# A change to a kernel

A Trainium2 kernel in raw Bass. Each change is traced through the code before it is run; then its result is given, and at the end why.

## The inputs

The reference program's inputs, by name, type and shape:

~~~text
x: float32 [64, 32, 256]
ctx_1024: float32 [64, 257, 256]
mask_Bx1xSxS2_bf0: bool [64, 1, 32, 257]
L0_xattn_q_w: float32 [256, 256]
L0_xattn_q_b: float32 [256]
L0_xattn_k_w: float32 [256, 256]
L0_xattn_k_b: float32 [256]
L0_xattn_v_w: float32 [256, 256]
L0_xattn_v_b: float32 [256]
L0_xattn_o_w: float32 [256, 256]
L0_xattn_o_b: float32 [256]
L0_attn_Wq: float32 [256, 256]
L0_attn_bq: float32 [256]
L0_attn_Wk: float32 [256, 256]
L0_attn_bk: float32 [256]
L0_attn_Wv: float32 [256, 256]
L0_attn_bv: float32 [256]
L0_attn_Wo: float32 [256, 256]
L0_attn_bo: float32 [256]
L0_ffn_weight: float8_e4m3fn [256, 256]
L0_ffn_weight_scale: float32 []
L0_ffn_bias: float32 [256]
L1_xattn_w_q: float32 [256, 256]
L1_xattn_b_q: float32 [256]
L1_xattn_w_k: float32 [256, 256]
L1_xattn_b_k: float32 [256]
L1_xattn_w_v: float32 [256, 256]
L1_xattn_b_v: float32 [256]
L1_xattn_w_o: float32 [256, 256]
L1_xattn_b_o: float32 [256]
L1_attn_gate_w1: float32 [256, 64]
L1_attn_gate_b1: float32 [64]
L1_attn_gate_w2: float32 [64, 32]
L1_attn_gate_b2: float32 [32]
L1_attn_U_w: float32 [256, 32]
L1_attn_V_w: float32 [256, 32]
L1_attn_conv_w: float32 [256, 3]
L1_attn_out_w: float32 [32, 256]
L1_attn_out_b: float32 [256]
L1_ffn_router_w: float32 [256, 8]
L1_ffn_router_b: float32 [8]
L1_ffn_sw1: float32 [256, 512]
L1_ffn_sb1: float32 [512]
L1_ffn_sw2: float32 [512, 256]
L1_ffn_sb2: float32 [256]
L1_ffn_rw1: float32 [8, 256, 512]
L1_ffn_rb1: float32 [8, 512]
L1_ffn_rw2: float32 [8, 512, 256]
L1_ffn_rb2: float32 [8, 256]
~~~

## The kernel

This version passes the check below. Parts that the changes do not touch are left out, as marked.

~~~python
from contextlib import ExitStack
import numpy as np
import concourse.bass as bass
from concourse import mybir
F32 = mybir.dt.float32
F32R = mybir.dt.float32r
BF16 = mybir.dt.bfloat16
I32 = mybir.dt.int32
U8 = mybir.dt.uint8
FP8 = mybir.dt.float8e4
ALU = mybir.AluOpType
ACT = mybir.ActivationFunctionType
AX = mybir.AxisListType
B, S, D = 64, 32, 256
SK = 257
SP = SK + SK % 2
P = 128
NT = B * S // P
BT = P // S
H, DH = 16, 16
G = H // BT
DO = DH + 1
L = BT
LAST = 32
KC = D // P
U = 4
R, GH = 32, 64
E, HID = 8, 512
HM = HID // P
TG = 4
TOP = 2
SLOTS = (TOP * B * S + E * (P - 1)) // P
# ... lines 33 to 36 left out
def build(nc, a):
    with ExitStack() as ctx:
        def sb(name, shape, dt=F32):
            return ctx.enter_context(nc.sbuf_tensor(name, shape, dt))
        def sem(name):
            return ctx.enter_context(nc.semaphore(name))
        x1_weights = ctx.enter_context(ExitStack())
        def x1_sb(name, shape, dt=F32):
            return x1_weights.enter_context(nc.sbuf_tensor(name, shape, dt, side="right"))
        class Scratch(ExitStack):
            def __call__(self, name, shape, dt=F32):
                return self.enter_context(nc.sbuf_tensor(name, shape, dt))
        psum = ctx.enter_context(nc.psum_tensor("psum", [P, 8, 512], F32))
# ... lines 50 to 53 left out
        ident = sb("ident", [P, P])
# ... lines 55 to 65 left out
        def hold(eng, semaphore, count):
            if eng not in passed:
                passed[eng] = sem(f"passed_{len(passed)}")
            eng.wait_ge(semaphore, count)
            eng.sem_inc(passed[eng], 1)
        def link(dve, ins, n=1):
            ins.then_inc(chain, 1)
# ... lines 73 to 84 left out
        def pool_rstd(pool, stats, count, g):
# ... lines 86 to 90 left out
            own = slice(g * U, (g + 1) * U)
# ... lines 92 to 124 left out
        def dve_rstd(dve, n):
# ... lines 126 to 132 left out
            ins = nc.vector.tensor_tensor(r, r, s, ALU.mult)
            ins.then_inc(rstd_ready, 1)
# ... lines 135 to 154 left out
        for name, cross in (("xattn0", True), ("attn0", False)):
            c = Small(name, cross)
            c.weights_loaded, c.bias_product = sem(f"{name}_weights_loaded"), sem(f"{name}_bias_product")
            c.bias_ready, c.qk_bias_loaded = sem(f"{name}_bias_ready"), sem(f"{name}_qk_bias_loaded")
            c.ctx_loaded = [sem(f"{name}_ctx_loaded{u}") for u in range(U if cross else 0)]
# ... lines 160 to 172 left out
        def small_tensor(pe):
            def bias_product(c):
                pe.wait_ge(c.weights_loaded, 16 * 4)
# ... lines 176 to 179 left out
            def step(n, live):
# ... lines 181 to 188 left out
                if live(3):
                    t, u = n(3)
                    pe.wait_ge(sm["pT_ready"], t + 1)
# ... lines 192 to 198 left out
                    mm.then_inc(sm["pv_done"], 1)
# ... lines 200 to 211 left out
                if live(0):
                    t, u = n(0)
                    c = layer(t)
                    kv = sm_cT if c.cross else sm_xT
                    pe.wait_ge(c.weights_loaded, 16 * 4)
# ... lines 217 to 219 left out
                    if c.cross:
                        pe.wait_ge(c.ctx_loaded[u], 16 // U * (t - u) + 16)
# ... lines 222 to 227 left out
                    nc.tensor.matmul(psum[:, QK + t % 2, :], bias_pick[:], c.b_parts[:], start=False, stop=True,
                                     skip_group_check=True).then_inc(sm["qk_done"], 1)
                if live(0):
                    t, u = n(0)
                    c = layer(t)
                    kv = sm_cT if c.cross else sm_xT
# ... lines 234 to 262 left out
        def small_scalar(act):
            nc.scalar.preload_act_table(ACT.Exp)
            act.wait_ge(sm_zeroed, 2)
            def step(n, live):
# ... lines 267 to 275 left out
                if live(0):
# ... lines 277 to 280 left out
                    nc.scalar.activation(sm_xT[:, u, :, :].rearrange("p k s -> p (k s)"), psum[:, XT, 0:D],
                                         ACT.Copy).then_inc(sm["xT_ready"], 1)
                if live(1):
                    t, u = n(1)
                    act.wait_ge(sm["v_done"], t + 1)
                    if t >= U:
                        act.wait_ge(sm["pv_done"], t - U + 1)
                    nc.scalar.activation(sm_v[:, u, :, 0:DH], psum[:, V, 0:D].rearrange("p (h d) -> p h d", d=DH),
                                         ACT.Copy).then_inc(sm["v_ready"], 1)
                if live(4):
                    t, u = n(4)
                    act.wait_ge(sm["oT_done"], t + 1)
                    if t >= U:
                        act.wait_ge(sm["out_done"], t - U + 1)
                    nc.scalar.activation(sm_oT[:, u, :, :].rearrange("p k s -> p (k s)"), psum[:, OUT, 0:D],
                                         ACT.Copy).then_inc(sm["oT_ready"], 1)
                if live(2):
# ... lines 298 to 303 stand in the diff
        def small_vector(dve):
            def bias(c):
                dve.wait_ge(c.bias_product, 1)
                dve.wait_ge(c.weights_loaded, 16 * 4)
                nc.vector.tensor_tensor(c.b_o[:], psum[:, OUT, 0:D], c.b_o[:], ALU.add).then_inc(c.bias_ready, 1)
            bias(smalls[0])
            dve.wait_ge(sm_zeroed, 2)
            heads = lambda v: v.rearrange("p (h d) -> p h d", d=DH)
            def step(n, live):
                if live(4):
                    t, u = n(4)
                    dve.wait_ge(sm["rinv_ready"], t + 1)
                    if t >= U:
                        dve.wait_ge(sm["oT_done"], t - U + 1)
                    nc.vector.tensor_tensor(heads(sm_o[:, u, :]), psum[:, O, 0:H * DO].rearrange("p (h d) -> p h d", d=DO)[:, :, 0:DH],
                                            sm_rinv[:, u, :].unsqueeze(2).broadcast_to([P, H, DH]), ALU.mult).then_inc(sm["o_ready"], 1)
# ... lines 320 to 336 left out
                if live(2):
                    t, u = n(2)
                    dve.wait_ge(sm["scores_done"], t + 1)
                    nc.vector.tensor_reduce(sm_max[:, u, :], psum[:, SC + t % 2, :].rearrange("p (h s) -> p h s", s=S), AX.X,
                                            ALU.max).then_inc(sm["max_ready"], 1)
                if live(3):
                    t, u = n(3)
                    dve.wait_ge(sm["pv_done"], t + 1)
                    nc.vector.reciprocal(sm_rinv[:, u, :], psum[:, O, DH:H * DO:DO]).then_inc(sm["rinv_ready"], 1)
# ... lines 346 to 354 left out
                if live(2):
                    t, u = n(2)
                    dve.wait_ge(sm["max_ready"], t + 1)
                    nc.vector.tensor_tensor(sm_p[:, u, :].rearrange("p (h s) -> p h s", s=S),
                                            psum[:, SC + t % 2, :].rearrange("p (h s) -> p h s", s=S),
                                            sm_max[:, u, :].unsqueeze(2).broadcast_to([P, H, S]), ALU.subtract).then_inc(sm["shifted"], 1)
# ... lines 361 to 381 left out
                if live(2):
                    t, u = n(2)
                    dve.wait_ge(sm["exp_ready"], t + 1)
                    if t >= U:
                        dve.wait_ge(sm["pv_done"], t - U + 1)
                    nc.vector.transpose(sm_pT[:, u, :], sm_p[:, u, :]).then_inc(sm["pT_ready"], 1)
# ... lines 388 to 400 left out
        def small_bias(pool, c):
            def split(ins):
                ins.then_inc(sm["bias_split"], 1)
# ... lines 404 to 406 left out
            low = slice(2 * S, P)
# ... lines 408 to 414 left out
        def small_pool(pool):
# ... lines 416 to 419 left out
            for t in range(len(smalls) * NT):
# ... lines 421 to 425 left out
                if t == 8:
                    small_bias(pool, smalls[1])
                if t >= 10 and t % U == 2 and (t - 10) // U < NT // U + 2:
                    g = (t - 10) // U
# ... lines 430 to 435 stand in the diff
        f8_bits = sb("f8_bits", [P, KC * D], U8)
        f8_w = sb("f8_w", [P, KC, D], BF16)
        f8 = {s: sem(f"ffn0_{s}") for s in (
            "weights_loaded", "w_ready", "norm_ready", "amax_ready", "scale_ready", "inv_ready", "scaled", "exponent_ready",
# ... lines 440 to 444 left out
        def ffn_weights(dve):
            dve.wait_ge(f8["weights_loaded"], 16 * 3)
# ... lines 447 to 474 left out
        def ffn_outputs(dve, i):
# ... lines 476 to 478 left out
                dve.wait_ge(f8["out_done"], U * i + 2 * (u // 2 + 1))
                dve.wait_ge(f8["x_biased"], t + 1)
                nc.vector.scalar_tensor_tensor(out=x[:, t, :], in0=fed(u), scalar=f8_total[:, i % 2, u:u + 1],
                                               in1=x[:, t, :], op0=ALU.mult, op1=ALU.add).then_inc(f8["x_updated"], 1)
# ... lines 483 to 489 stand in the diff
                if i > 0:
                    ffn_magic(dve, i)
                    ffn_outputs(dve, i - 1)
                if i + 1 < ROUNDS:
                    ffn_scales(dve, i + 1)
                for u in range(U):
                    dve.wait_ge(f8["added"], U * i + u + 1)
                    nc.vector.tensor_tensor(f8_q[:, u, :], f8_xn[:, i % 2, u, :], f8_magic[:, u, :], ALU.subtract).then_inc(f8["q_ready"], 1)
# ... lines 498 to 517 left out
        def ffn_tensor(pe, i):
# ... lines 519 to 528 left out
            for v in range(PAIRS):
# ... lines 530 to 532 left out
                for u in range(2 * v, 2 * v + 2):
                    for k in range(KC):
                        mm = nc.tensor.matmul(fed(u), f8_qT[:, u, k, :], f8_w[:, k, :], start=(k == 0), stop=(k == KC - 1),
                                              skip_group_check=True)
# ... lines 537 to 543 left out
        def ffn_scalar(act):
            def scale(i):
                act.wait_ge(f8["inv_ready"], i + 1)
                for u in range(U):
                    v = f8_xn[:, i % 2, u, :]
# ... lines 549 to 554 stand in the diff
                if i > 0:
                    queries_normalise(act, i - 1)
                for v in range(PAIRS):
                    act.wait_ge(f8["qT_done"], U * i + 2 * v + 2)
                    if i > 0:
                        act.wait_ge(f8["out_done"], U * (i - 1) + 2 * v + 2)
                    nc.scalar.activation(f8_qT[:, 2 * v:2 * v + 2, :, :].rearrange("p u k s -> p (u k s)"),
                                         psum[:, v, :].bitcast(BF16)[:, 0:2 * D], ACT.Copy).then_inc(f8["qT_ready"], 2)
# ... lines 563 to 574 left out
        x1_wq = x1_sb("x1_wq", [P, KC, D])
        x1_wk = x1_sb("x1_wk", [P, KC, D])
        x1_wv = x1_sb("x1_wv", [P, KC, D])
        x1_wo = x1_sb("x1_wo", [P, KC, D])
        x1_bq = x1_sb("x1_bq", [P, KC])
# ... lines 580 to 605 stand in the diff
                    pe.wait_ge(x1["xT_ready"], PAIRS * (i - 1) + v + 1)
                for n in range(2):
                    for k in range(KC):
                        mm = nc.tensor.transpose(psum[:, 4 + v, (n * KC + k) * P:(n * KC + k + 1) * P],
                                                 x1_xn[:, 2 * v + n, k * P:(k + 1) * P], ident[:])
                mm.then_inc(x1["xT_done"], 1)
            pe.wait_ge(x1["xT_ready"], PAIRS * (i + 1))
# ... lines 613 to 621 left out
        def queries_normalise(act, i):
            group_ready(act, "xattn1", i)
            if i > 0:
                act.wait_ge(x1["xT_done"], PAIRS * i)
# ... lines 626 to 629 left out
        def queries_scalar(act, i):
            if i > 0:
                act.wait_ge(x1["q_done"], KC * i)
            for v in range(PAIRS):
                act.wait_ge(x1["xT_done"], PAIRS * i + v + 1)
                nc.scalar.activation(x1_xT[:, :, v * 2 * P:(v + 1) * 2 * P].rearrange("p k (u s) -> p k u s", u=2),
                                     psum[:, 4 + v, :].rearrange("p (u k s) -> p k u s", u=2, k=KC), ACT.Copy).then_inc(x1["xT_ready"], 1)
# ... lines 637 to 640 left out
        def context_high(act, t, par, k):
            act.wait_ge(x1["ctx_loaded"], 16 * (t + 1))
            nc.scalar.activation(x1_cs[par][0][:, k, :], x1_ctx[:, k, :], ACT.Copy).then_inc(x1["ctx_high"], 1)
        def mask(act, t, par):
            act.wait_ge(x1["mask_loaded"], 16 * (t + 1))
# ... lines 646 to 654 stand in the diff
        def kv_bank(n):
            return psum[:, n % 2, :]
        def place(kind, b=0):
            return next(n for n, (k, bb, _) in enumerate(PIECES) if (k, bb) == (kind, b))
        def kv_count(n, t):
            return len(PIECES) // 2 * (t + 1) + n // 2 - (LEAD // 2 - 1)
        def kv_free(eng, n, t):
            eng.wait_ge(x1[f"kv{n % 2}_free"], kv_count(n, t))
        def kv_done(eng, n, t):
            eng.wait_ge(x1[f"kv{n % 2}_done"], kv_count(n, t))
        def kv_taken(eng, n, t):
            eng.wait_ge(x1[f"kv{n % 2}_free"], kv_count(n, t) + 1)
# ... lines 667 to 677 left out
        def exact(out, pairs, first, last, **kw):
            for n, (v, w) in enumerate(pairs):
                mm = nc.tensor.matmul(out, v, w, start=(first and n == 0), stop=(last and n == len(pairs) - 1), **kw)
            return mm
        def parts(v, w):
# ... lines 683 to 690 stand in the diff
            kind, b, whose = PIECES[n]
            kv_free(pe, n, t)
            if kind == "none" or not there:
                pe.sem_inc(x1[f"kv{n % 2}_done"], 1)
                pe.sem_inc(x1[f"kv{n % 2}_free"], 1)
                return
            ct = x1_cs[(par + 1) % 2 if whose == 1 else par]
# ... lines 698 to 708 stand in the diff
                               k == 0, k == KC - 1)
            elif kind == "v":
                for c0 in range(2):
                    cols = slice(b * SP + c0 * P, b * SP + (c0 + 1) * P)
                    for k in range(KC):
# ... lines 714 to 720 stand in the diff
                    mm = nc.tensor.matmul(out[:, 0:D], x1_oT[:, k * P:(k + 1) * P], x1_wo[:, k, :],
                                          start=(k == 0), stop=(k == KC - 1))
            mm.then_inc(x1[f"kv{n % 2}_done"], 1)
        def x1_tensor(pe):
            pe.wait_ge(f8["x_updated"], NT)
            def piece(n, t, par, there):
                x1_piece(pe, n, t, par, there)
            def scores(t, par, b):
                for m in range(KC):
                    kv_taken(pe, place(f"k{m}", b), t - (b == 0))
                if b == 0:
                    pe.wait_ge(x1["q_spread"], t + 1)
                if not (isinstance(t, int) and t + b == 0):
                    pe.wait_ge(x1["max_ready"], J * t + G * b)
                for m in range(KC):
                    for rg in range(G):
                        rows = slice(32 * rg, 32 * rg + 32)
# ... lines 738 to 740 left out
            def turn(t, b, c):
# ... lines 742 to 744 left out
                pe.wait_ge(x1["exp_ready"], J * t + G * b + CB * (c + 1))
                if not (isinstance(n, int) and n == 0):
                    pe.wait_ge(x1["pT_ready"], n)
# ... lines 748 to 751 left out
                mm.then_inc(x1["pT_done"], 1)
            def values(t, b, c):
                pe.wait_ge(x1["pT_ready"], 2 * BT * t + 2 * b + c + 1)
                if c == 0:
                    kv_taken(pe, place("v", b), t - (b == 0))
                    if b == 0 and not (isinstance(t, int) and t == 0):
                        pe.wait_ge(x1["heads_ready"], t)
                for r in range(CB):
                    rg = CB * c + r
                    n = column(b, rg)
                    for k in range(2):
                        for j in range(L):
                            mm = nc.tensor.matmul(psum[S * j:S * (j + 1), 7, n * DH:(n + 1) * DH], x1_pT[:, c, r, k, j * S:(j + 1) * S],
                                                  x1_v[:, b % 2, k, (j * G + rg) * DH:(j * G + rg + 1) * DH],
                                                  start=(b == 0 and rg == 0 and k == 0), stop=False, skip_group_check=True)
# ... lines 767 to 775 stand in the diff
                for b in range(BT):
                    if own:
                        scores(t, par, b)
                    if b == 0:
                        piece(0, t, par, before)
                        if before:
                            values(t - 1, BT - 1, 1)
                    elif own:
                        values(t, b - 1, 1)
                    here = own if b < BT - 1 else after
                    k = place("k0", (b + 1) % BT)
                    piece(k, t, par, here)
                    if b == 0 and before:
                        last_key(t)
                    piece(k + 1, t, par, here)
                    if own:
                        turn(t, b, 0)
# ... lines 793 to 807 stand in the diff
                nc.scalar.activation(x1_v[:, b % 2, :, :].rearrange("p c n -> p (c n)"), kv_bank(n),
                                     ACT.Copy).then_inc(x1[f"kv{n % 2}_free"], 1)
            take_values(place("v", 0), -1)
            def tile(t, par, before, own, after):
                for b in range(BT):
# ... lines 813 to 824 stand in the diff
                            nc.scalar.activation(x1_p[:, n, :], x1_s[:, rg, :], ACT.Exp, bias=x1_nmax[:, par, n:n + 1], scale=-1.0,
                                                 accum_out=x1_sum[:, par, n:n + 1]).then_inc(x1["exp_ready"], 1)
                    if after and b in (0, 1):
                        context_high(act, t + 1, 1 - par, b)
                    if after and b == 2:
                        mask(act, t + 1, 1 - par)
                    if own if b < BT - 1 else after:
                        take_values(place("v", (b + 1) % BT), t)
            x1_tiles(act, tile)
        def x1_vector(dve):
            def take_keys(b, t):
                for m in range(KC):
                    n = place(f"k{m}", b)
                    kv_done(dve, n, t)
                    nc.vector.tensor_scalar(x1_k[:, b % 2, m, :], kv_bank(n)[:, 0:SP], x1_bk[:, m:m + 1], None,
                                            ALU.add).then_inc(x1[f"kv{n % 2}_free"], 1)
            take_keys(0, -1)
            def tile(t, par, before, own, after):
                for b in range(BT):
                    if own:
                        if b == 0:
                            dve.wait_ge(x1["mask_ready"], 1 + t + 1)
                        hold(dve, x1["scores_done"], BT * t + b + 1)
                        for rg in range(G):
# ... lines 849 to 851 left out
                            nc.vector.tensor_tensor_reduce(out=x1_s[:, rg, :], in0=psum[:, 2 + rg, 0:SK], in1=x1_mask[par][:, b, :], scale=1.0,
                                                           scalar=-2 * MASKED, op0=ALU.add, op1=ALU.min,
                                                           accum_out=x1_nmax[:, par, n:n + 1]).then_inc(x1["max_ready"], 1)
                    if b == 0 and before:
                        dve.wait_ge(x1["exp_ready"], J * t)
                        nmax, rinv = x1_nmax[:, 1 - par, :], x1_rinv[:]
                        nc.vector.tensor_scalar(x1_void[:], nmax, 1e10, 0.0, ALU.mult, ALU.mult)
                        nc.vector.reciprocal(rinv, x1_sum[:, 1 - par, :]).then_inc(x1["rinv_ready"], 1)
                        dve.wait_ge(x1["rinv_ready"], 2 * t - 1)
                        nc.vector.tensor_tensor(rinv, rinv, x1_void[:], ALU.add).then_inc(x1["rinv_ready"], 1)
                    if own if b < BT - 1 else after:
                        take_keys((b + 1) % BT, t)
                    if b == 0 and before:
                        dve.wait_ge(x1["rinv_ready"], 2 * t)
                        dve.wait_ge(x1["last_done"], t)
                        nc.vector.tensor_tensor(x1_o[:].rearrange("p (n d) -> p n d", d=DH),
                                                psum[:, 7, 0:D].rearrange("p (n d) -> p n d", d=DH),
                                                x1_rinv[:].unsqueeze(2).broadcast_to([P, J, DH]), ALU.mult).then_inc(x1["heads_ready"], 1)
                    for c in range(2):
                        if b == 1 and c == 1 and before:
# ... lines 872 to 875 left out
                            nc.vector.tensor_tensor(row, kv_bank(n)[:, 0:D], row, ALU.add).then_inc(x1[f"kv{n % 2}_free"], 1)
# ... lines 877 to 879 left out
                        dve.wait_ge(x1["pT_done"], n + 1)
                        if not (isinstance(n, int) and n < 2):
                            dve.wait_ge(x1["pv_done"], n - 1)
                        nc.vector.tensor_copy(x1_pT[:, c].rearrange("p r k s -> p (r k s)"), psum[:, 6, :]).then_inc(x1["pT_ready"], 1)
                    if b == 0 and before:
                        dve.wait_ge(x1["heads_ready"], t)
                        nc.vector.transpose(x1_oT[:], x1_o[:]).then_inc(x1["oT_ready"], 1)
                    if b == BT - 1 and before:
                        n = place("out")
                        hold(dve, x1[f"kv{n % 2}_free"], kv_count(n, t) + 1)
                        nc.vector.bn_stats(bn_out[:, bass.ds(t - 1, 1), :].rearrange("p o c -> p (o c)"),
                                           x[:, bass.ds(t - 1, 1), :].rearrange("p o c -> p (o c)")).then_inc(x1["stats_ready"], 1)
# ... lines 892 to 898 stand in the diff
                nc.gpsimd.tensor_tensor(low[:], w[:], high[:].bitcast(F32), ALU.subtract).then_inc(x1["w_split"], 1)
        def x1_context(eng, t, par):
            high, low = x1_cs[par]
            eng.wait_ge(x1["ctx_high"], KC * (t + 1))
            eng.tensor_tensor(low[:], x1_ctx[:], high[:].bitcast(F32), ALU.subtract).then_inc(x1["ctx_split"], 1)
        def x1_queries(pool, t, par):
            if isinstance(t, int) and t == 0:
                pool.wait_ge(x1["q_ready"], KC)
            for half in range(2):
                for m in range(KC):
                    ins = nc.gpsimd.tensor_tensor(x1_qs[:, par, m, :, half * S:(half + 1) * S],
# ... lines 910 to 917 stand in the diff
            def tile(t, par, before, own, after):
                if after:
                    if before:
                        pool.wait_ge(x1["scores_done"], BT * t + 1)
                    x1_context(pool, t + 1, 1 - par)
                    x1_queries(pool, t + 1, 1 - par)
# ... lines 924 to 939 stand in the diff
        mx_b1 = sb("mx_b1", [GH, 1])
        mx_w2 = sb("mx_w2", [GH, R])
        mx_b2 = sb("mx_b2", [GH + R, 1])
        mx_conv = sb("mx_conv", [P, KC, 3])
# ... lines 944 to 946 left out
        mx = {s: sem(f"mix1_{s}") for s in (
            "weights_loaded", "taps_ready", "bias_ready", "norm_ready", "xT_done", "xT_ready", "huv_done", "h_ready",
# ... lines 949 to 951 left out
        def mix_vector(dve):
            dve.wait_ge(mx["weights_loaded"], 16 * 8)
# ... lines 954 to 987 left out
        def mix_tensor(pe):
            pe.wait_ge(mx["weights_loaded"], 16 * 8)
# ... lines 990 to 997 left out
            for i in range(ROUNDS):
# ... lines 999 to 1016 left out
                for u in range(U):
                    nc.tensor.matmul(bank(u, 0)[:, 0:D], mx_glob[on_u, u * P:(u + 1) * P], mx_wo[on_u, :], start=False, stop=True,
                                     skip_group_check=True).then_inc(mx["out_done"], 1)
        def mix_scalar(act):
# ... lines 1021 to 1023 left out
            def take(i):
                for u in range(U):
                    act.wait_ge(mx["xT_done"], U * i + (u // 2 + 1) * 2)
                    for j, (s0, s1) in enumerate(((0, S - 1), (0, S), (1, S))):
                        src = turned(u).rearrange("p (k b s) -> p k b s", k=KC, b=BT)
                        dst = mx_xT[i % 2][:, j, :, 1 + u * P:1 + (u + 1) * P].rearrange("p k (b s) -> p k b s", b=BT)
                        ins = nc.scalar.activation(dst[:, :, :, s0:s1], src[:, :, :, s0:s1], ACT.Copy)
                    ins.then_inc(mx["xT_ready"], 1)
# ... lines 1032 to 1057 left out
        me_rows = nc.dram_tensor("moe1_rows", (NT * P, D), F32).ap()
# ... lines 1059 to 1066 left out
        def moe_prep_vector(dve):
            dve.wait_ge(me["weights_loaded"], 16 * 14)
# ... lines 1069 to 1071 left out
        def moe_prep_tensor(pe):
            pe.wait_ge(me["weights_loaded"], 16 * 14)
# ... lines 1074 to 1093 left out
        def moe_prep_scalar(act):
            act_sqrt(act, "moe1")
            def turn(i):
                for v in range(PAIRS):
                    n = PAIRS * i + v
                    ready(act, "xT_done", n + 1)
                    nc.scalar.activation(me_xT[:, :, n * 2 * P:(n + 1) * 2 * P].rearrange("p k (u s) -> p k u s", u=2),
                                         turned_tokens(i, v).rearrange("p (u k s) -> p k u s", u=2, k=KC),
                                         ACT.Copy).then_inc(me["xT_ready"], 1)
# ... lines 1103 to 1105 left out
            nc.scalar.activation(me_pr[:], me_pr[:], ACT.Exp).then_inc(me["exp_ready"], 1)
        def moe_gates(dve):
# ... lines 1108 to 1111 left out
            nc.vector.tensor_tensor(me_pr[:], me_pr[:], me_st[:].unsqueeze(2).broadcast_to(wide), ALU.subtract).then_inc(me["logits_read"], 1)
            dve.wait_ge(me["exp_ready"], 1)
# ... lines 1114 to 1129 left out
        def moe_slots(dve):
            ready(dve, "counted", 1)
            wide = [P, E, NT]
            before, count = (counts(k).rearrange("p (e t) -> p e t", e=E) for k in range(2))
# ... lines 1134 to 1151 left out
            place = [P, TOP * NT, SLOTS]
            nc.vector.tensor_tensor(me_at, me_high[:].unsqueeze(2).broadcast_to(place),
                                    me_first[:].unsqueeze(1).broadcast_to(place), ALU.is_equal).then_inc(me["high_ready"], 1)
# ... lines 1155 to 1166 left out
        def tokens_here(c):
            here = [P, NT, P]
            n = slice(c * NT, (c + 1) * NT)
            nc.vector.tensor_tensor(me_here[:, n, :], me_low[:, n].unsqueeze(2).broadcast_to(here),
                              me_lane[:].unsqueeze(1).broadcast_to(here), ALU.is_equal).then_inc(me["here_ready"], 1)
# ... lines 1172 to 1245 left out
        def tokens_place(act):
            ready(act, "high_ready", 1)
            nc.scalar.activation(me_place[:, :, 0], me_at, ACT.Copy, scale=me_row1[:, 0:1]).then_inc(me["place_ready"], 1)
# ... lines 1249 to 1272 left out
        def slot_tensor(pe):
# ... lines 1274 to 1286 left out
            for i in range(SLOTS + 1):
# ... lines 1288 to 1307 left out
                own = e
                if i + 1 < SLOTS:
                    e = expert_of(pe, i + 1)
        def slot_scalar(act):
            def turn(i):
# ... lines 1313 to 1315 left out
                nc.scalar.activation(me_sT[:, i % 2].rearrange("p k s -> p (k s)"), psum[:, 4 + i % 2, 0:D], ACT.Copy).then_inc(me["sT_ready"], 1)
# ... lines 1317 to 1319 left out
            for i in range(SLOTS):
# ... lines 1321 to 1326 left out
                for m in range(HM):
                    ins = nc.scalar.activation(me_hT[:, i % 2, m, :], psum[:, i % 2, m * P:(m + 1) * P], ACT.Gelu,
                                               bias=me_eb1[:, bass.ds(e, 1), m:m + 1].rearrange("p e m -> p (e m)"))
                ins.then_inc(me["s_h_ready"], 1)
# ... lines 1331 to 1357 left out
        def moe_pool(pool):
            pool.wait_ge(me["weights_loaded"], 16 * 14)
# ... lines 1360 to 1377 left out
        def moe_sync(sp):
# ... lines 1379 to 1382 left out
            for dst, src in ((me_keep, "keep"), (me_one, "one"), (me_first, "first"), (me_count, "count"), (me_lane, "lane"),
                             (me_tile, "tile"), (me_spare, "spare"), (me_row1, "row1"), (me_again, "again")):
                sp.dma_start(dst[:], a[f"moe1_{src}"]).then_inc(me["weights_loaded"], 16)
# ... lines 1386 to 1389 left out
            rows = me_rows.rearrange("(t p) c -> p t c", p=P)
            for gr in range(NG):
                ready(sp, "norm_ready", TG * (gr + 1))
                sp.dma_start(rows[:, TG * gr:TG * (gr + 1), :], me_xn[:, TG * gr:TG * (gr + 1), :]).then_inc(me["rows_written"], 16)
# ... lines 1394 to 1407 left out
        with Scratch() as scratch:
# ... lines 1409 to 1432 left out
            sm_k = scratch("sm_k", [P, 2, H // 2, 4, DH])
# ... lines 1434 to 1442 left out
        with Scratch() as scratch:
            x1_p = scratch("x1_p", [P, J, SK])
            x1_k = scratch("x1_k", [P, 2, KC, SP])
            x1_s = scratch("x1_s", [P, G, SK])
# ... lines 1447 to 1463 stand in the diff
            mx_taps = scratch("mx_taps", [P, KC, 3, P])
            mx_xT = [scratch(f"mx_xT{n}", [P, 3, KC, U * P + 2]) for n in range(2)]
            mx_h = scratch("mx_h", [GH, U * P])
            mx_gate = scratch("mx_gate", [GH + R, U * P])
# ... lines 1468 to 1528 left out
        def _(sp):
# ... lines 1530 to 1535 left out
            for c in smalls:
                sp.dma_start(c.b_qk[:], a[f"{c.name}_b_qk"]).then_inc(c.qk_bias_loaded, 16)
                for w, dst in (("w_qkv", c.w_qkv), ("w_o", c.w_o), ("b_v", c.b_v), ("b_o", c.b_o)):
                    sp.dma_start(dst[:], a[f"{c.name}_{w}"]).then_inc(c.weights_loaded, 16)
                if c.cross:
                    for u in range(U):
                        sp.dma_start(sm_cT[:, u], a["ctx32"][u]).then_inc(c.ctx_loaded[u], 16)
            sp.dma_start(f8_bits[:], a["ffn0_w"]).then_inc(f8["weights_loaded"], 16)
            sp.dma_start(f8_ws[:], a["ffn0_ws"]).then_inc(f8["weights_loaded"], 16)
            sp.dma_start(f8_bias[:], a["ffn0_bias"]).then_inc(f8["weights_loaded"], 16)
            c = small["xattn0"]
            for t in range(U, NT):
# ... lines 1548 to 1554 stand in the diff
                sp.dma_start(dst, a[f"mix1_{src}"]).then_inc(mx["weights_loaded"], 16)
            for dst, src in ((me_ws, "ws"), (me_b1, "b1"), (me_b2, "b2"), (me_rw, "rw"), (me_rb, "rb")):
                sp.dma_start(dst[:], a[f"moe1_{src}"]).then_inc(me["weights_loaded"], 16)
            sp.dma_start(x1_ctx[:], a["ctx"][0]).then_inc(x1["ctx_loaded"], 16)
            sp.dma_start(x1_mask8[:], a["mask"][0]).then_inc(x1["mask_loaded"], 16)
            with sp.Fori(1, NT) as t:
                hold(sp, x1["ctx_split"], t)
                sp.dma_start(x1_ctx[:], a["ctx"][t]).then_inc(x1["ctx_loaded"], 16)
                hold(sp, x1["mask_ready"], 1 + t)
                sp.dma_start(x1_mask8[:], a["mask"][t]).then_inc(x1["mask_loaded"], 16)
            moe_sync(sp)
        @block.tensor
        def _(pe):
            pe.wait_ge(consts_loaded, 16 * 8)
# ... lines 1569 to 1574 stand in the diff
                    queries_tensor(pe, i - 1)
            x1_first_pieces(pe)
            queries_tensor(pe, ROUNDS - 1)
            x1_tensor(pe)
            mix_tensor(pe)
# ... lines 1580 to 1620 left out
        def _(pool):
            pool.sem_inc(x1["mask_ready"], 1)
# ... lines 1623 to 1628 left out
            nc.gpsimd.tensor_copy(ident_b[:], ident[:]).then_inc(consts_cast, 1)
            nc.gpsimd.tensor_copy(causal_b[:], causal[:]).then_inc(consts_cast, 1)
            nc.gpsimd.tensor_copy(bias_pick[:], bias_rows[:].broadcast_to([P, P])).then_inc(consts_cast, 1)
# ... lines 1632 to 1636 left out
def layout(inputs):
    f = {k: np.asarray(v) for k, v in inputs.items()}
    out = {}
    rows = lambda w: np.ascontiguousarray(w.reshape(KC, P, -1).transpose(1, 0, 2))
    wide = lambda v: np.ascontiguousarray(np.broadcast_to(v.reshape(1, -1), (P, v.size)))
    half = np.array([h * DH + d for h in range(H) for d in list(range(0, DH, 2)) + list(range(1, DH, 2))])
    out["x"] = f["x"].reshape(B * S, D)
    ctx = f["ctx_1024"].reshape(NT, BT, SK, KC, P).transpose(0, 4, 3, 1, 2)
# ... lines 1645 to 1651 stand in the diff
    out["mask"] = np.ascontiguousarray(np.broadcast_to(masks, (NT, L, S, BT, SK))).reshape(NT, P, BT * SK)
    for name, q, k, v, o, perm in (
            ("xattn0", "L0_xattn_q", "L0_xattn_k", "L0_xattn_v", "L0_xattn_o", slice(None)),
            ("attn0", "q", "k", "v", "o", half)):
        if name == "xattn0":
# ... lines 1657 to 1661 left out
        out[f"{name}_w_qkv"] = rows(np.concatenate([w[0][:, perm], w[1][:, perm], w[2]], axis=1))
        out[f"{name}_w_o"] = rows(w[3])
        out[f"{name}_b_qk"] = wide(np.concatenate([b[0][perm], b[1][perm]]))
# ... lines 1665 to 1698 left out
    out["moe1_one"] = np.ones((P, E), np.float32)
    out["moe1_first"] = wide(P * np.arange(SLOTS, dtype=np.float32))
    out["moe1_lane"] = wide(np.arange(P, dtype=np.float32))
    out["moe1_tile"] = wide(P * np.arange(TOP * NT, dtype=np.float32))
    out["moe1_spare"] = (P * (TOP * NT + np.arange(SLOTS))[None] + np.arange(P)[:, None]).astype(np.float32)
    out["moe1_row1"] = (1 + np.arange(P, dtype=np.float32)).reshape(P, 1)
    out["moe1_count"] = np.stack([np.triu(np.ones((P, P), np.float32), 1), np.ones((P, P), np.float32)], axis=1)
    p = np.arange(P)
    out["ident"] = np.eye(P, dtype=np.float32)
    out["eps"] = np.full((P, 1), EPS, np.float32)
    out["bias_rows"] = (p[:, None] % S + (p[:, None] >= 3 * S) == 0).astype(np.float32)
    freqs = 1.0 / 10000.0 ** (np.arange(DH // 2) / (DH // 2))
    ang = (p % S)[:, None] * freqs[None]
# ... lines 1712 to 1719 stand in the diff
def kernel(**inputs):
    import concourse.bacc as bacc
    from concourse.bass_utils import run_bass_kernel_spmd
    arrays = layout(inputs)
    nc = bacc.Bacc("TRN2", target_bir_lowering=False, num_devices=1)
    args = {}
    for name, v in arrays.items():
        args[name] = nc.dram_tensor(f"in_{name}", v.shape, mybir.dt.from_np(v.dtype), kind="ExternalInput").ap()
    args["out"] = nc.dram_tensor("out_x", (B * S, D), F32, kind="ExternalOutput").ap()
    build(nc, args)
    r = run_bass_kernel_spmd(nc, [{f"in_{k}": v for k, v in arrays.items()}], core_ids=[0])
    return r.results[0]["out_x"].reshape(B, S, D)
~~~

## The check

Each version is built for the chip and then run in the instruction-level simulator with its race detector on. The run must end, and the outputs must be finite and agree with the reference within bounds. A version can fail by a data race, a semaphore race, a deadlock, NaN or inf, wrong values, a read of memory that it has not written, or a refusal by the build. The simulator fills memory that was never written with NaN and refuses most reads of bytes that still belong to an earlier tile.

## Change 1, to the kernel above

~~~diff
--- before.py
+++ after.py
@@ -298,6 +298,10 @@
                     t, u = n(2)
                     act.wait_ge(sm["shifted"], t + 1)
                     nc.scalar.activation(sm_p[:, u, :], sm_p[:, u, :], ACT.Exp, scale=DH ** -0.5).then_inc(sm["exp_ready"], 1)
+                if n(0)[0] == 20:
+                    act.wait_ge(x1["weights_loaded"], 16 * 9)
+                    nc.scalar.activation(x1_cls[0][:].rearrange("p k c -> p (k c)"), x1_cl[:].rearrange("p k c -> p (k c)"),
+                                         ACT.Copy).then_inc(x1["last_high"], 1)
                 if n(0)[0] == len(smalls) * NT + 1:
                     ffn_normalise(act, 0)
             steps(4, step)
@@ -430,6 +434,9 @@
                     pool_rstd(pool, sm["stats_ready"], U * (g + 1), g % (NT // U))
                 if t == 20:
                     x1_pool_weights(pool)
+                if t == 23:
+                    pool.wait_ge(x1["last_high"], 1)
+                    nc.gpsimd.tensor_tensor(x1_cls[1][:], x1_cl[:], x1_cls[0][:].bitcast(F32), ALU.subtract).then_inc(x1["last_split"], 1)
         PAIRS = U // 2
         f8_bias = sb("f8_bias", [P, D])
         f8_ws = sb("f8_ws", [P, 1])
@@ -483,7 +490,7 @@
             for u in range(U):
                 row_stats(dve, U * i + u, f8["x_updated"], U * i + u + 1, f8["stats_ready"])
         def ffn_vector(dve):
-            dve.wait_ge(x1["weights_loaded"], 16 * 8)
+            dve.wait_ge(x1["weights_loaded"], 16 * 9)
             dve.wait_ge(x1["bias_product"], 1)
             nc.vector.tensor_tensor(x1_bo[:], psum[:, 6, 0:D], x1_bo[:], ALU.add).then_inc(x1["bias_ready"], 1)
             for i in range(ROUNDS):
@@ -549,6 +556,7 @@
                     nc.scalar.activation(v, v, ACT.Identity, scale=f8_inv[:, u:u + 1]).then_inc(f8["scaled"], 1)
             scale(0)
             ffn_normalise(act, 1)
+            x1_last_scalar(act)
             for i in range(ROUNDS):
                 if i + 1 < ROUNDS:
                     scale(i + 1)
@@ -580,26 +588,46 @@
         x1_bk = x1_sb("x1_bk", [P, KC])
         x1_bv = x1_sb("x1_bv", [P, KC, P])
         x1_bo = x1_sb("x1_bo", [P, D])
-        x1_ctx = x1_sb("x1_ctx", [P, KC, BT * SP + LAST])
+        x1_ctx = x1_sb("x1_ctx", [P, KC, BT * SP])
+        x1_cl = x1_sb("x1_cl", [P, KC, NT * LAST])
+        x1_cls = [x1_sb(f"x1_cl{n}", [P, KC, NT * LAST], F32R) for n in ("h", "l")]
+        x1_vl = x1_sb("x1_vl", [P, NT // U, D])
         x1_mask8 = x1_sb("x1_mask8", [P, BT * SK], U8)
         x1_wks = [x1_sb(f"x1_wk{n}", [P, KC, D], F32R) for n in ("h", "l")]
         x1_wvs = [x1_sb(f"x1_wv{n}", [P, KC, D], F32R) for n in ("h", "l")]
-        row_pick = x1_sb("row_pick", [LAST, D])
+        row_pick = x1_sb("row_pick", [P, D])
         half_scale = x1_sb("half_scale", [P, 2])
         x1 = {s: sem(f"xattn1_{s}") for s in (
             "weights_loaded", "bias_product", "bias_ready", "norm_ready", "xT_done", "xT_ready", "q_done", "q_ready",
-            "zeroed", "w_split", "ctx_loaded", "ctx_high", "ctx_split", "mask_loaded", "mask_ready",
+            "w_split", "ctx_loaded", "ctx_high", "ctx_split", "mask_loaded", "mask_ready",
             "q_spread", "kv0_done", "kv1_done", "kv0_free", "kv1_free", "scores_done",
-            "max_ready", "exp_ready", "pT_done", "pT_ready", "pv_done", "last_done", "vlbd_ready", "rinv_ready",
+            "max_ready", "exp_ready", "pT_done", "pT_ready", "pv_done", "last_done", "vlbd_ready", "rinv_ready", "last_high", "last_split", "vl_done", "vl_ready",
             "heads_ready", "oT_ready", "x_biased", "stats_ready")}
         J = BT * G
         def x1_bias_product(pe):
-            pe.wait_ge(x1["weights_loaded"], 16 * 8)
+            pe.wait_ge(x1["weights_loaded"], 16 * 9)
             pe.wait_ge(sm["o_ready"], len(smalls) * NT)
             for k in range(KC):
                 mm = nc.tensor.matmul(psum[:, 6, 0:D], x1_bv[:, k, :], x1_wo[:, k, :], start=(k == 0), stop=(k == KC - 1))
             mm.then_inc(x1["bias_product"], 1)
+        def vl_bank(g):
+            return psum[:, 4 + g // 2, g % 2 * D:(g % 2 + 1) * D]
+        def x1_last_values(pe):
+            pe.wait_ge(x1["last_split"], 1)
+            pe.wait_ge(x1["w_split"], 4)
+            for g in range(NT // U):
+                for k in range(KC):
+                    mm = exact(vl_bank(g), parts([c[:, k, g * P:(g + 1) * P] for c in x1_cls], [w[:, k, :] for w in x1_wvs]),
+                               k == 0, k == KC - 1)
+                mm.then_inc(x1["vl_done"], 1)
+        def x1_last_scalar(act):
+            for v in range(PAIRS):
+                act.wait_ge(x1["vl_done"], 2 * (v + 1))
+                nc.scalar.activation(x1_vl[:, 2 * v:2 * v + 2, :].rearrange("p g c -> p (g c)"), psum[:, 4 + v, :],
+                                     ACT.Copy).then_inc(x1["vl_ready"], 2)
         def queries_tensor(pe, i):
+            if i == 0:
+                pe.wait_ge(x1["vl_ready"], NT // U)
             for v in range(PAIRS):
                 pe.wait_ge(x1["norm_ready"], U * i + 2 * v + 2)
                 if i > 0:
@@ -646,9 +674,9 @@
             nc.scalar.activation(x1_mask[par][:].rearrange("p b s -> p (b s)"), x1_mask8[:], ACT.Copy, scale=-MASKED).then_inc(x1["mask_ready"], 1)
         PIECES = [("plT", 0, -1), ("k0", 1, 0), ("k1", 1, 0), ("v", 1, 0),
                   ("k0", 2, 0), ("k1", 2, 0), ("v", 2, 0), ("out", 0, -1),
-                  ("k0", 3, 0), ("k1", 3, 0), ("v", 3, 0), ("vl", 0, 0),
-                  ("k0", 0, 1), ("k1", 0, 1), ("v", 0, 1), ("none", 0, 0)]
-        LEAD = 12
+                  ("k0", 3, 0), ("k1", 3, 0), ("v", 3, 0),
+                  ("k0", 0, 1), ("k1", 0, 1), ("v", 0, 1)]
+        LEAD = 11
         CB = BT // 2
         def column(b, rg):
             return (rg // CB) * 2 * BT + b * CB + rg % CB
@@ -683,8 +711,9 @@
             return ((v[0], w[0]), (v[0], w[1]), (v[1], w[0]))
         def x1_first_pieces(pe):
             pe.wait_ge(x1["w_split"], 4)
-            for k in range(2):
+            for k in ((LEAD - 1) % 2, 0, 1):
                 pe.sem_inc(x1[f"kv{k}_free"], 1)
+            pe.sem_inc(x1[f"kv{(LEAD - 1) % 2}_done"], 1)
             for n in range(LEAD, len(PIECES)):
                 x1_piece(pe, n, -1, 1, True)
         def x1_piece(pe, n, t, par, there):
@@ -698,11 +727,7 @@
             out = kv_bank(n)
             if kind == "k0" and b == 0:
                 pe.wait_ge(x1["ctx_split"], t + 1 + 1)
-            if kind == "vl":
-                for k in range(KC):
-                    mm = exact(out[0:LAST, 0:D], parts([c[:, k, BT * SP:] for c in ct], [w[:, k, :] for w in x1_wvs]),
-                               k == 0, k == KC - 1)
-            elif kind in ("k0", "k1"):
+            if kind in ("k0", "k1"):
                 m = slice(int(kind[1]) * P, int(kind[1]) * P + P)
                 for k in range(KC):
                     mm = exact(out[:, 0:SP], parts([w[:, k, m] for w in x1_wks], [c[:, k, b * SP:(b + 1) * SP] for c in ct]),
@@ -714,7 +739,8 @@
                         mm = exact(out[:, c0 * D:(c0 + 1) * D], parts([c[:, k, cols] for c in ct], [w[:, k, :] for w in x1_wvs]),
                                    k == 0, k == KC - 1, skip_group_check=True)
             elif kind == "plT":
-                mm = nc.tensor.transpose(out[0:J, 0:P], x1_p[:, :, SK - 1], ident[:])
+                low = LAST * ((t - 1) % U)
+                mm = nc.tensor.matmul(out[low:low + J, 0:P], x1_p[:, :, SK - 1], ident[:], start=True, stop=True, skip_group_check=True)
             elif kind == "out":
                 pe.wait_ge(x1["oT_ready"], t + 1 + whose)
                 for k in range(KC):
@@ -767,9 +793,10 @@
                 mm.then_inc(x1["pv_done"], 1)
             def last_key(t):
                 kv_taken(pe, place("plT"), t)
-                hold(pe, x1["vlbd_ready"], t)
+                pe.wait_ge(x1["vlbd_ready"], (t - 1) // U + 1)
+                rows = slice(LAST * ((t - 1) % U), LAST * ((t - 1) % U + 1))
                 for j in range(L):
-                    mm = nc.tensor.matmul(psum[S * j:S * (j + 1), 7, 0:D], x1_plT[:, j * S:(j + 1) * S], x1_vlbd[:, j, :],
+                    mm = nc.tensor.matmul(psum[S * j:S * (j + 1), 7, 0:D], x1_plT[rows, j * S:(j + 1) * S], x1_vlbd[rows, (t - 1) // U, j, :],
                                           start=False, stop=True, skip_group_check=True)
                 mm.then_inc(x1["last_done"], 1)
             def tile(t, par, before, own, after):
@@ -793,15 +820,12 @@
                     piece(k + 2, t, par, here)
                     if b == 1:
                         piece(place("out"), t, par, before)
-                    elif b > 1:
-                        piece(k + 3, t, par, own)
                     if own:
                         turn(t, b, 1)
                         values(t, b, 0)
             x1_tiles(pe, tile)
         def x1_scalar(act):
             nc.scalar.preload_act_table(ACT.Exp)
-            act.wait_ge(x1["zeroed"], 1)
             def take_values(n, t):
                 b = PIECES[n][1]
                 kv_done(act, n, t)
@@ -813,12 +837,8 @@
                     if b == 0 and before:
                         n = place("plT")
                         kv_done(act, n, t)
-                        nc.scalar.activation(x1_plT[0:J, :], kv_bank(n)[0:J, 0:P], ACT.Copy).then_inc(x1[f"kv{n % 2}_free"], 1)
+                        nc.scalar.activation(x1_plT[:], kv_bank(n)[:, 0:P], ACT.Copy).then_inc(x1[f"kv{n % 2}_free"], 1)
                     if own:
-                        if b == BT - 1:
-                            n = place("vl")
-                            kv_done(act, n, t)
-                            nc.scalar.activation(x1_vl[:], kv_bank(n)[0:LAST, 0:D], ACT.Copy).then_inc(x1[f"kv{n % 2}_free"], 1)
                         for rg in range(G):
                             n = column(b, rg)
                             act.wait_ge(x1["max_ready"], J * t + G * b + rg + 1)
@@ -892,7 +912,7 @@
             x1_tiles(dve, tile)
             dve.wait_ge(x1["stats_ready"], NT)
         def x1_pool_weights(pool):
-            pool.wait_ge(x1["weights_loaded"], 16 * 8)
+            pool.wait_ge(x1["weights_loaded"], 16 * 9)
             for w, (high, low) in ((x1_wk, x1_wks), (x1_wv, x1_wvs)):
                 nc.gpsimd.tensor_copy(high[:], w[:]).then_inc(x1["w_split"], 1)
                 pool.wait_ge(x1["w_split"], 1 if w is x1_wk else 3)
@@ -910,8 +930,17 @@
                                                   x1_qT[:, m, bass.ds(t * P, P)].rearrange("p (b s) -> p b s", s=S),
                                                   half_scale[:, half:half + 1].unsqueeze(2).broadcast_to([P, BT, S]), ALU.mult)
             ins.then_inc(x1["q_spread"], 1)
+        def last_rows(pool):
+            pool.wait_ge(x1["vl_ready"], NT // U)
+            shape = [P, 2, BT, 2 * DH]
+            for g in range(NT // U):
+                for j in range(L):
+                    ins = nc.gpsimd.tensor_tensor(
+                        x1_vlbd[:, g, j, :].rearrange("p (c b r) -> p c b r", c=2, b=BT),
+                        x1_vl[:, g, j * 2 * 2 * DH:(j + 1) * 2 * 2 * DH].rearrange("p (c r) -> p c r", c=2).unsqueeze(2).broadcast_to(shape),
+                        row_pick[:].rearrange("p (c b r) -> p c b r", c=2, b=BT), ALU.mult)
+                ins.then_inc(x1["vlbd_ready"], 1)
         def x1_pool(pool):
-            nc.gpsimd.memset(x1_plT[:], 0.0).then_inc(x1["zeroed"], 1)
             pool.wait_ge(x1["bias_ready"], 1)
             pool.wait_ge(x1["norm_ready"], NT)
             pool.wait_ge(x1["q_ready"], KC * NT // U)
@@ -924,16 +953,8 @@
                 if own:
                     row = x[:, bass.ds(t, 1), :].rearrange("p o c -> p (o c)")
                     nc.gpsimd.tensor_tensor(row, row, x1_bo[:], ALU.add).then_inc(x1["x_biased"], 1)
-                    if before:
-                        pool.wait_ge(x1["last_done"], t)
-                    kv_taken(pool, place("vl"), t)
-                    shape = [LAST, 2, BT, 2 * DH]
-                    for j in range(L):
-                        ins = nc.gpsimd.tensor_tensor(
-                            x1_vlbd[:, j, :].rearrange("p (c b r) -> p c b r", c=2, b=BT),
-                            x1_vl[:, j * 2 * 2 * DH:(j + 1) * 2 * 2 * DH].rearrange("p (c r) -> p c r", c=2).unsqueeze(2).broadcast_to(shape),
-                            row_pick[:].rearrange("p (c b r) -> p c b r", c=2, b=BT), ALU.mult)
-                    ins.then_inc(x1["vlbd_ready"], 1)
+                    if not before:
+                        last_rows(pool)
             x1_tiles(pool, tile)
         on_u, on_v = slice(GH, GH + R), slice(GH + R, GH + 2 * R)
         mx_w = sb("mx_w", [P, KC, GH + 2 * R])
@@ -1447,17 +1468,16 @@
             x1_xT = scratch("x1_xT", [P, KC, U * P])
             x1_qT = scratch("x1_qT", [P, KC, NT * P])
             x1_mask = [scratch(f"x1_mask{n}", [P, BT, SK], BF16) for n in range(2)]
-            x1_cs = [[scratch(f"x1_ctx{par}{n}", [P, KC, BT * SP + LAST], F32R) for n in ("h", "l")] for par in range(2)]
+            x1_cs = [[scratch(f"x1_ctx{par}{n}", [P, KC, BT * SP], F32R) for n in ("h", "l")] for par in range(2)]
             x1_qs = scratch("x1_qs", [P, 2, KC, BT, 2 * S])
             x1_v = scratch("x1_v", [P, 2, 2, D])
-            x1_vl = scratch("x1_vl", [LAST, D])
-            x1_vlbd = scratch("x1_vlbd", [LAST, L, D])
+            x1_vlbd = scratch("x1_vlbd", [P, NT // U, L, D])
             x1_nmax = scratch("x1_nmax", [P, 2, J])
             x1_sum = scratch("x1_sum", [P, 2, J])
             x1_rinv = scratch("x1_rinv", [P, J])
             x1_void = scratch("x1_void", [P, J])
             x1_pT = scratch("x1_pT", [P, 2, 2, 2, P])
-            x1_plT = scratch("x1_plT", [LAST, P])
+            x1_plT = scratch("x1_plT", [P, P])
             x1_o = scratch("x1_o", [P, D])
             x1_oT = scratch("x1_oT", [P, D])
         with Scratch() as scratch:
@@ -1548,7 +1568,7 @@
                 sp.wait_ge(sm["v_done"], t - U + 1)
                 sp.dma_start(sm_cT[:, t % U], a["ctx32"][t]).then_inc(c.ctx_loaded[t % U], 16)
             for dst, src in ((x1_wq, "wq"), (x1_wk, "wk"), (x1_wv, "wv"), (x1_wo, "wo"), (x1_bq, "bq"), (x1_bk, "bk"),
-                             (x1_bv, "bv"), (x1_bo, "bo")):
+                             (x1_bv, "bv"), (x1_bo, "bo"), (x1_cl, "cl")):
                 sp.dma_start(dst[:], a[f"xattn1_{src}"]).then_inc(x1["weights_loaded"], 16)
             for dst, src in ((mx_w[:], "w"), (mx_b1[:], "b1"), (mx_w2[:], "w2"), (mx_b2[on_u, :], "b2"), (mx_conv[:], "conv"),
                              (mx_wo[on_u, :], "wo"), (mx_bo[:], "bo"), (mx_keep[on_v, :], "keep")):
@@ -1569,6 +1589,7 @@
             pe.wait_ge(consts_cast, 3)
             small_tensor(pe)
             x1_bias_product(pe)
+            x1_last_values(pe)
             for i in range(ROUNDS):
                 ffn_tensor(pe, i)
                 if i > 0:
@@ -1645,7 +1666,8 @@
     pairs = np.concatenate([ctx, ctx[..., 2 * SK - SP:SK]], axis=-1)
     order = [b for _ in range(2) for b in range(BT) for _ in range(2)]
     last = ctx[..., SK - 1][..., order * (LAST // len(order))]
-    out["ctx"] = np.concatenate([pairs.reshape(NT, P, KC, BT * SP), last], axis=-1)
+    out["ctx"] = pairs.reshape(NT, P, KC, BT * SP)
+    out["xattn1_cl"] = last.transpose(1, 2, 0, 3).reshape(P, KC, NT * LAST)
     out["ctx32"] = np.ascontiguousarray(
         ctx[..., :S].reshape(NT, P, KC, BT * S))
     masks = f["mask_Bx1xSxS2_bf0"].reshape(NT, 1, BT, S, SK).transpose(0, 1, 3, 2, 4)
@@ -1712,8 +1734,8 @@
     out["rope_cos"] = np.concatenate([np.cos(ang), np.cos(ang)], 1).astype(np.float32)
     out["rope_sin"] = np.concatenate([-np.sin(ang), np.sin(ang)], 1).astype(np.float32)
     out["causal"] = np.where(np.arange(S)[None] > (p % S)[:, None], CAUSAL, 0.0).astype(np.float32)
-    out["row_pick"] = np.zeros((LAST, D), np.float32)
-    out["row_pick"][0:BT * G] = np.repeat(np.eye(BT * G, dtype=np.float32), DH, axis=1)
+    one = np.repeat(np.eye(BT * G, dtype=np.float32), DH, axis=1)
+    out["row_pick"] = np.concatenate([one, np.zeros((LAST - BT * G, D), np.float32)] * U)
     out["half_scale"] = (((p[:, None] // DH) % 2 == np.arange(2)[None]) * -DH ** -0.5).astype(np.float32)
     out["mix1_keep"] = np.ascontiguousarray(np.broadcast_to((np.arange(U * P) % S != 0).astype(np.float32), (R, U * P)))
     return {k: np.ascontiguousarray(v) for k, v in out.items()}
~~~

### Trace

1. The diff, hunk by hunk.
- `small_scalar`: at step 20, an ACT copy `x1_cl` -> `x1_cls[0]`, inc `last_high`.
- `small_pool`: at t == 23, a wait on `last_high`, then `x1_cls[1]`, inc `last_split`.
- `ffn_vector`, `x1_bias_product`, `x1_pool_weights`: 16 * 8 becomes 16 * 9.
- `ffn_scalar`: `x1_last_scalar` after `ffn_normalise(act, 1)`.
- Buffers: `x1_ctx` and `x1_cs` lose LAST columns; new `x1_cl`, `x1_cls`, `x1_vl` [P, 4, 256]; `row_pick` has 128 rows; `x1_vlbd` is [P, 4, 4, 256]; `x1_plT` is [P, P].
- `x1_last_values` uses banks 4 and 5; `queries_tensor` waits on `vl_ready`.
- PIECES goes from 16 to 14 entries, LEAD from 12 to 11; the seeding changes.
- `plT` becomes a matmul at partition `low`; `last_key` takes rotated rows.
- ACT copies all of `x1_plT`; the `zeroed` memset and wait go.
- Pool: `last_rows` runs once; the waits on `last_done` and the taken "vl" piece go.
- DMA gains "cl"; the layout gains `xattn1_cl` and a new `row_pick`.

2. Host shapes. `ctx` is (16, 128, 2, 4, 257). `order` has 2*4*2 = 16 entries, repeated twice, so `last` is (16, 128, 2, 32). `transpose(1, 2, 0, 3)` and the reshape give [128, 2, 512], which is `x1_cl`. Columns 128g to 128g+127 hold tiles 4g to 4g+3, 32 each. `row_pick` is (16 + 16 zero rows) * 4 = 128 rows. Tile t-1 thus has rows 32*((t-1)%4) of group (t-1)//4, as `last_key` indexes.

3. Does the ninth DMA arrive before its readers? SP issues the weights after its `ctx32` loop, whose last wait is `v_done` >= 12. ACT at step 20 and Pool at t = 20 come later. All printed waits want the full 144. Pool at t = 23 waits for an ACT copy that does not need that Pool point. No cycle is printed here.

4. `x1_last_values`: for g = 0, `vl_bank` is bank 4, columns 0:256; g = 1 is bank 4, columns 256:512; g = 2 and 3 are bank 5. The start of g = 1 clears the written bits of g = 0, but that group is complete. The Trainium skill says the PSUM clear touches bits and not data, so both halves survive. M = 128, N = 256 and K = 128 are legal. ACT waits `vl_done` 2, then 4, and copies [P, 512] out. `vl_ready` reaches 4, and `pe.wait_ge(x1["vl_ready"], NT // U)` keeps the later transposes out of 4 and 5.

5. Could a small-layer reader still be in bank 4 or 5? PE passed `o_ready` for all 32 tiles in `x1_bias_product`. That follows the Q/K, score, V and O reads. Only the OUT bank can have a later reader, and its number is in left-out lines. This is not settled, and no printed line shows a conflict.

6. ACT waits for `vl_done` after `scale(0)`. `scale(0)` needs DVE, and PE issues `bias_product` before `x1_last_values`. PE needs `w_split` and `last_split` from Pool, both in the small phase. The chain ends.

7. The kv counters. `kv_count` = 7*(t+1) + n//2 - 4. The lead pieces are 11 (bank 1), 12 (bank 0), 13 (bank 1). Counts at t = -1 are 1, 2, 2. Seeding gives `kv0_free` = 2, `kv1_free` = 1, `kv0_done` = 1. Piece 11 finds 1 and makes `kv1_done` 1. Piece 12 finds 2 and makes `kv0_done` 2. DVE frees it to 3, and piece 0 at t = 0 wants 7 - 4 = 3. Piece 13 wants 2 after DVE freed 11; after ACT's take it is 3, and piece 1 at t = 0 wants 3. The counts match.

8. Issue order in a tile: b = 0 gives 0, 1, 2, 3; b = 1 gives 4, 5, 6, 7; b = 2 gives 8, 9, 10; b = 3 gives 11, 12, 13. All fourteen are consecutive. Is there a new cycle? Piece 11 waits for 9, freed by DVE in b = 2. Piece 12 waits for 10, freed by ACT at the end of b = 2, which needs the b = 2 maxima. Piece 13 waits for 11, freed by DVE after the b = 3 maxima, whose scores PE issued before. Piece 0 of the next tile waits for 12 (DVE), piece 1 for 13 (ACT after the b = 3 exponentials). None needs a later PE instruction.

9. `plT` writes only `out[low:low + J, 0:P]`, J = 16, while ACT reads all 128 rows. At t = 1 the other rows hold piece 12's keys, written in all partitions, columns 0:257. At t = 16 piece 12 is skipped and bank 0 keeps piece 10's values over 512 columns. Both are finite and written. `last_key` reads 32 rows: 16 are real, 16 are stale but multiplied by `x1_vlbd` rows that `row_pick` made zero. Hence no NaN, and dropping the memset is covered by the full copy. The product with `ident` gives the transpose.

10. `x1_plT` reuse: ACT's next copy waits for `kv_done` of the next plT, which PE issues after `last_key`; matmuls complete in order. `x1_p` is likewise protected by that wait. `last_key` stays on one row tile per tile and writes a different partition quadrant for each j. The neighbouring `values` matmuls use all rows.

11. `last_rows`: [P, 2, 4, 32] on all three operands, SBUF only, legal for Pool. `vlbd_ready` rises once per g, to 4; PE waits (t-1)//4 + 1, which is 1 at t = 1 and 4 at t = 16. With no later rewrite, the removed `last_done` wait guarded nothing else: `x1_qs` and the low context keep `scores_done`, and `x_biased` only adds to row t.

12. Is `low` buildable? `isinstance(t, int)` guards and `bass.ds(t - 1, 1)` suggest that `t` can be a runtime value in a middle tile. Then `low:low + J` and `rows` would be runtime partition slices of matmul operands, and `(t - 1) // U` a runtime index. `x1_tiles` is left out, so whether PE's `t` is an integer is not shown. For integers the bases 0, 32, 64 and 96 are legal. This is the largest open risk, together with `hold` becoming a plain wait.

13. Space. The right side grows by 4096 + 8192 + 4096 - 256 = 16128 bytes. The scratch grows by 12288 - 1024 - 1024 = 10240. The printed x1 scratch comes to about 118 KB and the right side to about 45 KB per partition. The rest, `x` and the feed-forward and mixer buffers, cannot be totalled, but no overflow follows from the printed shapes.

14. Weighing. Counters, order, stale rows and group layout all close. The riskiest new access is the full read of bank 0 into `x1_plT`, closed by the earlier full-height pieces and the zero rows of `row_pick`. What remains is a build refusal over runtime partition slices or space (H), then a bank 4/5 overlap with an unseen reader (B). The forecast is a pass, with moderate confidence.

Verdict before the run: it passes the check (chance of passing: 60 in 100).

### Result

The version passed the check. It also gave the right result on a Trainium2 chip.

## Why change 1 passed

A near version failed with a data race:

~~~text
PsumBankConflict: PSUM bank conflict (core 0): Activation READ(psum) and the earlier PE WRITE(psum) both use PSUM bank 4, partitions 0-31, and nothing orders them: the earlier instruction is PE instruction #3538 and engine Activation is only synchronized with PE instructions through #3532.
Prior Instruction I-4253 :  PE Matmult out=[dt.float32@psum_set+2304:[[4096, 128], [1, 256]]] in=[dt.float32r@x1_wvh_set+256:[[512, 128], [1, 256]], dt.float32r@x1_cll_set+640:[[1024, 128], [1, 128]]] start_tensor_calc=False stop_tensor_calc=True tile_size=(128, 128) tile_position=(0, 0)  update:S[xattn1_vl_done]++1
[cut]
~~~

From that version to this one:

~~~diff
--- before.py
+++ after.py
@@ -622,7 +622,8 @@
                 mm.then_inc(x1["vl_done"], 1)
         def x1_last_scalar(act):
-            for g in range(NT // U):
-                act.wait_ge(x1["vl_done"], g + 1)
-                nc.scalar.activation(x1_vl[:, g, :], vl_bank(g), ACT.Copy).then_inc(x1["vl_ready"], 1)
+            for v in range(PAIRS):
+                act.wait_ge(x1["vl_done"], 2 * (v + 1))
+                nc.scalar.activation(x1_vl[:, 2 * v:2 * v + 2, :].rearrange("p g c -> p (g c)"), psum[:, 4 + v, :],
+                                     ACT.Copy).then_inc(x1["vl_ready"], 2)
         def queries_tensor(pe, i):
             if i == 0:
~~~

The change breaks most easily where two `vl_bank` groups share a PSUM bank. g = 0 and 1 are the halves of bank 4; g = 2 and 3 are the halves of bank 5. Each group issues KC × 3 = 6 matmuls and raises `vl_done` once.

The near version waited `g + 1`, then read half a bank. ACT could start on g = 0 while PE was still writing g = 1 into the same bank. The message shows this: the write at `psum_set+2304` is 4 × 512 + 256, bank 4, second half. `x1_cll_set+640` is k = 1, g = 1. ACT was synchronised only through #3532, six matmuls before #3538, which is the end of g = 0.

The passing code waits `2 * (v + 1)` and reads `psum[:, 4 + v, :]` whole, so every group's write to the bank precedes the read; any group that PE still has to write then lies in the other bank. The deciding rule is in the message and in the Trainium skill's PSUM page: engines must be kept apart by bank and quadrant, and disjoint columns do not help. The reuse of these banks is held by `pe.wait_ge(x1["vl_ready"], NT // U)`.

The skill says such a collision is a hardware error with wrong reads; the near version on a chip is not run.

The trace in hindsight. Step 4 cites the deciding waits, "`vl_done` 2, then 4", but weighs only the written bits; it never asks whether ACT may read one half while PE writes the other, and step 14 calls the `x1_plT` copy riskiest. Step 9 is false in "columns 0:257": `out[:, 0:SP]` with SP = 258 is 0:258. Step 13 is false in "about 118 KB": the printed x1 scratch sums to 113,920 bytes. Neither affects the outcome. Steps 5, 12 and 13 rested on left-out lines; the result settles that it builds and fits, and that no bank 4 or 5 reader conflicts in the run.

To carry over. When a change puts two matmul groups into halves of one PSUM bank and another engine evacuates them, check that the reader's wait covers the last write to the whole bank, not only to its own half, unless PE waits for the read before it writes the other half.
